# A change to a kernel

A Trainium2 kernel in Tile for eight cores. Each change is traced through the code before it is run; then its result is given, and at the end why.

## The inputs

From the reference program:

~~~python
kernel_name = 'mk_seq_preln_d1_jaxref_r8_4159b4'
~~~

The reference program's inputs, by name, type and shape, before any split over the cores:

~~~text
L0_attn_x: bfloat16 [8, 256, 256]
L0_attn_log_decay: bfloat16 [16]
L0_attn_Wq: bfloat16 [256, 256]
L0_attn_Wk: bfloat16 [256, 256]
L0_attn_Wv: bfloat16 [256, 256]
L0_attn_Wo: bfloat16 [256, 256]
L0_attn_Wg1: bfloat16 [256, 16]
L0_attn_Wg2: bfloat16 [16, 256]
L0_attn_norm_w: bfloat16 [256]
L0_ffn_router_w: bfloat16 [256, 8]
L0_ffn_gate_w: bfloat16 [8, 256, 512]
L0_ffn_up_w: bfloat16 [8, 256, 512]
L0_ffn_down_w: bfloat16 [8, 512, 256]
~~~

## The kernel

This version passes the check below.

~~~python
import concourse.bass as bass
from concourse import mybir
BF = mybir.dt.bfloat16
F32 = mybir.dt.float32
F16 = mybir.dt.float16
I32 = mybir.dt.int32
AF = mybir.ActivationFunctionType
ALU = mybir.AluOpType
AX = mybir.AxisListType
EPS = 1e-5
BIG = 16384.0
GROUP = [list(range(8))]
def input_shard_spec():
    return {"L0_attn_x": (("core_a", "core_b", "hbm"), None, None)}
def kernel(tc, ins, outs):
    nc = tc.nc
    V, S, G, T = nc.vector, nc.scalar, nc.gpsimd, nc.tensor
    out = outs[0]
    i = {k[3:]: v for k, v in ins.items()}
    with tc.sbuf_pool(name="sb", bufs=1) as sb, tc.psum_pool(name="ps", bufs=8) as pp, tc.manual_schedule():
        def st(shape, dt, name):
            return sb.tile(shape, dt, name=name)
        def pt(dt=F32):
            return pp.tile([128, 512 if dt == F32 else 1024], dt, name="ps", tag="ps")
        x = st([128, 2, 256], BF, "x")
        nc.sync.dma_start(out=x[:], in_=i["attn_x"][0].rearrange("(a p) d -> p a d", p=128))
        ldb = st([128, 16], BF, "ldb")
        nc.scalar.dma_start(out=ldb[:], in_=i["attn_log_decay"][:][None, :].broadcast_to([128, 16]))
        def wload(eng, name, cols):
            t = st([128, 2, cols], BF, "w_" + name)
            eng.dma_start(out=t[:], in_=i[name].rearrange("(k p) e -> p k e", p=128))
            return t
        wq = wload(nc.sync, "attn_Wq", 256)
        wk = wload(nc.sync, "attn_Wk", 256)
        wv = st([128, 2, 272], BF, "wv")
        nc.sync.dma_start(out=wv[:, :, 0:256], in_=i["attn_Wv"].rearrange("(k p) e -> p k e", p=128))
        nc.sync.dma_start(out=wv[:, :, 256:272], in_=i["attn_Wg1"].rearrange("(k p) e -> p k e", p=128))
        wg2 = st([48, 256], BF, "wg2")
        g1s = st([48, 256], BF, "g1s")
        G.memset(wg2[:], 0.0)
        G.memset(g1s[:], 0.0)
        for r in (0, 32):
            nc.sync.dma_start(out=wg2[r : r + 16, :], in_=i["attn_Wg2"][:, :])
        wo = wload(nc.sync, "attn_Wo", 256)
        rw = wload(nc.sync, "ffn_router_w", 8)
        nw16 = st([128, 2], BF, "nw16")
        nc.sync.dma_start(out=nw16[:], in_=i["attn_norm_w"].rearrange("(a p) -> p a", a=2))
        gw = st([128, 8, 2, 512], BF, "gw")
        uw = st([128, 8, 2, 512], BF, "uw")
        dw = st([128, 8, 4, 256], BF, "dw")
        for e in range(8):
            nc.sync.dma_start(out=gw[:, e], in_=i["ffn_gate_w"][e].rearrange("(k p) f -> p k f", p=128))
            nc.sync.dma_start(out=uw[:, e], in_=i["ffn_up_w"][e].rearrange("(k p) f -> p k f", p=128))
            nc.sync.dma_start(out=dw[:, e], in_=i["ffn_down_w"][e].rearrange("(k p) f -> p k f", p=128))
        small = dict(allow_small_or_imprecise_dtypes=True)
        onesb = st([128, 512], BF, "onesb")
        V.memset(onesb[:], 1.0)
        scr = st([128, 2], F32, "scr")
        V.memset(scr[:], 0.0)
        def table(func):
            S.activation(scr[:, 1:2], scr[:, 0:1], func)
        def warm(n, cols=512):
            p = pt()
            for _ in range(n):
                T.matmul(p[:, 0:cols], lhsT=onesb[:, 0:128], rhs=onesb[:, 0:cols], start=True, stop=True)
        table(AF.Exp)
        warm(3)
        onesf = st([128, 128], F32, "onesf")
        V.memset(onesf[:], 1.0)
        meanw = st([128, 128], BF, "meanw")
        V.memset(meanw[:], 1.0 / 256.0)
        blk = st([128, 8, 16], F32, "blk")
        V.memset(blk[:], 1.0)
        mhalf = st([128, 2], F32, "mhalf")
        V.memset(mhalf[:], -0.5)
        epst = st([128, 2], F32, "epst")
        V.memset(epst[:, 0:1], EPS)
        V.memset(epst[:, 1:2], EPS * 306.25)
        idb = st([128, 128], BF, "idb")
        G.affine_select(out=idb[:], in_=onesb[:, 0:128], pattern=[[-1, 128]], compare_op=ALU.is_equal, fill=0.0, base=0, channel_multiplier=1)
        dif = st([128, 32], F32, "dif")
        G.iota(dif[:], pattern=[[4, 32]], base=0, channel_multiplier=-1, **small)
        V.tensor_scalar(dif[:], dif[:], -3.0, None, ALU.max)
        c03 = st([128, 4], F32, "c03")
        G.iota(c03[:], pattern=[[1, 4]], base=0, channel_multiplier=0, **small)
        c41 = st([128, 32], F32, "c41")
        G.iota(c41[:], pattern=[[4, 32]], base=1, channel_multiplier=0, **small)
        for c, b in ((1, 0), (-1, 15)):
            G.affine_select(out=blk[:], in_=blk[:], pattern=[[-16 * c, 8], [0, 16]], compare_op=ALU.is_ge, fill=0.0, base=b, channel_multiplier=c)
        idf = st([128, 128], F32, "idf")
        ktz = st([128, 2, 8, 32], F32, "ktz")
        G.memset(ktz[:].rearrange("p a b c -> p (a b c)"), 0.0)
        G.affine_select(out=idf[:], in_=onesf[:], pattern=[[-1, 128]], compare_op=ALU.is_equal, fill=0.0, base=0, channel_multiplier=1)
        vz = st([128, 2, 2, 8, 32], F32, "vz")
        V.memset(vz[:].rearrange("p a b c d -> p (a b c d)"), 0.0)
        xt = st([128, 2, 256], BF, "xt")
        pxt = pt(BF)
        for k in range(2):
            for t in range(2):
                T.transpose(pxt[:, 256 * k + 128 * t : 256 * k + 128 * t + 128], x[:, t, 128 * k : 128 * k + 128], idb[:])
        S.copy(xt[:].rearrange("p a b -> p (a b)"), pxt[:, 0:512])
        def ln_var(srcs, nm):
            mv = st([128, 2, 2], F32, "mv" + nm)
            bs = [st([128, 6], F32, f"bs{nm}{t}") for t in range(2)]
            for t in range(2):
                V.bn_stats(bs[t][:], srcs[t])
            for t in range(2):
                V.bn_aggr(mv[:, t], bs[t][:])
            return mv
        mv1 = ln_var([x[:, 0], x[:, 1]], "1")
        rstd = st([128, 2], F32, "rstd")
        V.tensor_scalar(rstd[:], mv1[:, :, 1], EPS, None, ALU.add)
        ee = st([128, 648], F32, "ee")
        dpa = [ee[:, 0:256].rearrange("p (a b) -> p a b", a=8), ee[:, 320:576].rearrange("p (a b) -> p a b", a=8)]
        dqa = ee[:, 256:320].rearrange("p (a b) -> p a b", a=16)
        qa = ee[:, 576:640].rearrange("p (a b) -> p a b", a=2)
        qb = ee[:, 640:648].rearrange("p (a b) -> p a b", a=2)
        def outer(eng, dst, l, r):
            n, m = dst.shape[1], dst.shape[2]
            eng.tensor_tensor(dst, l.unsqueeze(2).broadcast_to([128, n, m]), r.unsqueeze(1).broadcast_to([128, n, m]), ALU.mult)
        ldm = st([128, 2, 8], F32, "ldm")
        ldc = st([128, 2], F32, "ldc")
        outer(G, dpa[0], ldb[:, 0:8], dif[:])
        G.tensor_tensor(ldm[:], ldb[:].rearrange("p (a b) -> p a b", a=2), blk[:, :, 0].unsqueeze(1).broadcast_to([128, 2, 8]), ALU.mult)
        outer(G, dqa, ldb[:], c03[:])
        G.tensor_tensor(rstd[:], rstd[:], mhalf[:], ALU.pow)
        S.activation(ee[:, 0:320], ee[:, 0:320], AF.Exp)
        outer(V, dpa[1], ldb[:, 8:16], dif[:])
        V.tensor_reduce(ldc[:], ldm[:], AX.X, ALU.add)
        outer(V, qa, ldc[:], c41[:])
        outer(V, qb, ldc[:], c03[:])
        S.activation(ee[:, 320:648], ee[:, 320:648], AF.Exp)
        warm(1)
        pmean = pt()
        for k in range(2):
            T.matmul(pmean[:, 0:256], lhsT=meanw[:], rhs=xt[:, k, :], start=(k == 0), stop=(k == 1))
        xc = st([128, 2, 256], F32, "xc")
        xhi = st([128, 2, 256], BF, "xhi")
        xlo = st([128, 2, 256], BF, "xlo")
        for k in range(2):
            V.tensor_tensor(xc[:, k], xt[:, k], pmean[:, 0:256], ALU.subtract)
            S.copy(xhi[:, k], xc[:, k])
        for k in range(2):
            V.tensor_tensor(xlo[:, k], xc[:, k], xhi[:, k], ALU.subtract)
        table(AF.Silu)
        warm(2)
        pR = pt()
        rb = st([128, 256], F32, "rb")
        for t in range(2):
            T.matmul(pR[:, 128 * t : 128 * t + 128], lhsT=rstd[:, t : t + 1].broadcast_to([128, 128]), rhs=idf[:], start=True, stop=True)
        V.tensor_copy(rb[:], pR[:, 0:256])
        par = st([128, 2], F32, "par")
        V.tensor_reduce(par[:, 0:1], blk[:, 0::2, 0:1].rearrange("p a b -> p (a b)"), AX.X, ALU.add)
        V.tensor_reduce(par[:, 1:2], blk[:, 1::2, 0:1].rearrange("p a b -> p (a b)"), AX.X, ALU.add)
        pq = [pt(), pt()]
        pk = [pt(), pt()]
        def proj_qk(h):
            n = 0
            for k in range(2):
                for xx in (xhi, xlo):
                    for dst, w in ((pq[h], wq), (pk[h], wk)):
                        T.matmul(dst[:, 0:256], lhsT=w[:, k, 128 * h : 128 * h + 128], rhs=xx[:, k, :], start=(n == 0), stop=(n == 3))
                    n += 1
        def proj_tok(dst, w, t):
            n = 0
            for k in range(2):
                for xx in (xhi, xlo):
                    T.matmul(dst, lhsT=xx[:, k, 128 * t : 128 * t + 128], rhs=w[:, k, :], start=(n == 0), stop=(n == 3))
                    n += 1
        proj_qk(0)
        proj_qk(1)
        qT = st([128, 2, 256], F32, "qT")
        ks = st([128, 2, 256], F32, "ks")
        kTm = [st([128, 2, 256], F32, f"kT{j}") for j in range(2)]
        def scale_qk(h):
            V.tensor_tensor(qT[:, h], pq[h][:, 0:256], rb[:], ALU.mult)
            V.tensor_tensor(ks[:, h], pk[h][:, 0:256], rb[:], ALU.mult)
        def silu_qk(h):
            S.activation(qT[:, h], qT[:, h], AF.Silu)
            for j in range(2):
                S.activation(kTm[j][:, h], ks[:, h], AF.Silu, scale=par[:, j : j + 1])
        dm = st([128, 16, 128], F32, "dm")
        def dm_mul(eng, g):
            eng.tensor_tensor(
                dm[:, 2 * g : 2 * g + 2].rearrange("p h (a b) -> p h a b", b=4),
                dpa[g // 4][:, 2 * (g % 4) : 2 * (g % 4) + 2].unsqueeze(3).broadcast_to([128, 2, 32, 4]),
                dqa[:, 2 * g : 2 * g + 2].unsqueeze(2).broadcast_to([128, 2, 32, 4]),
                ALU.mult,
            )
        def dm_sel(g):
            G.affine_select(out=dm[:, 2 * g : 2 * g + 2], in_=dm[:, 2 * g : 2 * g + 2], pattern=[[0, 2], [1, 128]], compare_op=ALU.is_ge, fill=0.0, base=0, channel_multiplier=-1)
        for g in range(4):
            dm_mul(G, g)
            dm_sel(g)
        scale_qk(0)
        silu_qk(0)
        scale_qk(1)
        silu_qk(1)
        for g in range(4, 8):
            dm_mul(V, g)
            dm_sel(g)
        pv = [pt(), pt()]
        proj_tok(pv[0][:, 0:272], wv, 0)
        scd = st([128, 16, 2, 128], F32, "scd")
        sc = {}
        def scores(h):
            sc[h] = [pt() for _ in range(4)]
            for j in range(2):
                for t in range(2):
                    for g in range(4):
                        T.matmul(
                            sc[h][g][:, 256 * j + 128 * t : 256 * j + 128 * t + 128],
                            lhsT=kTm[j][32 * g : 32 * g + 32, h, 128 * t : 128 * t + 128],
                            rhs=qT[32 * g : 32 * g + 32, h, 128 * t : 128 * t + 128],
                            start=True, stop=True, tile_position=(32 * g, 0),
                        )
        def decay(h, g, how):
            hd = 8 * h + 2 * g
            dmb = dm[:, hd : hd + 2].unsqueeze(2).broadcast_to([128, 2, 2, 128])
            s4 = sc[h][g][:].rearrange("p (j a b) -> p j a b", j=2, a=2)
            if how == "copy":
                S.copy(scd[:, hd : hd + 2], s4)
            elif how == "pool":
                G.tensor_tensor(scd[:, hd : hd + 2], scd[:, hd : hd + 2], dmb, ALU.mult)
            else:
                V.tensor_tensor(scd[:, hd : hd + 2], s4, dmb, ALU.mult)
        rx = st([128, 2, 272], BF, "rx")
        ro = st([128, 2, 264], F32, "ro")
        woT = st([128, 2, 256], BF, "woT")
        rcf = st([128, 2, 8], F32, "rcf")
        rm = st([128, 8], F32, "rm")
        blks = st([128, 8], F32, "blks")
        nwh = st([128, 2], F32, "nwh")
        og = st([128, 2, 256], F32, "og")
        sq = st([128, 2, 256], F32, "sq")
        on = st([128, 2, 256], F32, "on")
        rr = st([128, 2, 16], F32, "rr")
        rre = st([128, 2, 16, 16], F32, "rre")
        po = {}
        def o_T(h, *tt):
            if 0 in tt:
                po[h] = pt()
            for t in tt:
                if t == 1:
                    for g in range(4):
                        gs = slice(32 * g, 32 * g + 32)
                        T.matmul(po[h][gs, 128:256], lhsT=smk[gs, 32 * h : 32 * h + 32], rhs=qdT[gs, h], start=True, stop=False, tile_position=(32 * g, 32 * g), skip_group_check=True)
                for j in range(2):
                    for g in range(4):
                        T.matmul(
                            po[h][32 * g : 32 * g + 32, 128 * t : 128 * t + 128],
                            lhsT=vz[:, t, j, 4 * h + g, :],
                            rhs=scd[:, 8 * h + 2 * g + j, t],
                            start=(t == 0 and j == 0), stop=(j == 1), tile_position=(0, 32 * g), skip_group_check=True,
                        )
        def gate_o(h):
            V.scalar_tensor_tensor(og[:, h], th[:, 256 * h : 256 * h + 256], 1.0, po[h][:, 0:256], ALU.add, ALU.mult)
            S.activation(sq[:, h], og[:, h], AF.Square)
        def rms(h):
            pms = pt()
            for t in range(2):
                T.matmul(pms[:, 8 * t : 8 * t + 8], lhsT=sq[:, h, 128 * t : 128 * t + 128], rhs=blks[:], start=True, stop=True)
            V.tensor_scalar(rr[:, h], pms[:, 0:16], EPS, None, ALU.add)
            V.reciprocal(rr[:, h], rr[:, h])
            S.activation(rre[:, h], rr[:, h].unsqueeze(2).broadcast_to([128, 16, 16]), AF.Sqrt)
        def norm_o(h):
            prb = pt()
            for t in range(2):
                T.transpose(prb[:, 128 * t : 128 * t + 128], rre[:, h, 8 * t : 8 * t + 8].rearrange("p a b -> p (a b)"), idf[:])
            V.scalar_tensor_tensor(on[:, h], og[:, h], nwh[:, h : h + 1], prb[:, 0:256], ALU.mult, ALU.mult)
        def project(t, h):
            ts = slice(128 * t, 128 * t + 128)
            T.matmul(px[t][:, 0:264], lhsT=on[:, h, ts], rhs=ro[:, h, :], start=False, stop=(h == 1))
        scores(0)
        decay(0, 3, "copy")
        proj_tok(pv[1][:, 0:272], wv, 1)
        pkt = pt()
        proj_tok(pkt[:, 0:256], wk, 0)
        pr = pt()
        for k in range(2):
            T.matmul(pr[:, 0:8], lhsT=onesb[:, 0:128], rhs=rw[:, k, :], start=(k == 0), stop=(k == 1))
        decay(0, 0, "dve")
        g1 = st([128, 2, 16], F32, "g1")
        ktok = st([128, 16, 16], F32, "ktok")
        def silu_v(t):
            vv = pv[t][:, 0:256].rearrange("p (a j c) -> p j a c", a=8, j=2)
            for j in range(2):
                S.activation(vz[:, t, j, :, 16 * j : 16 * j + 16], vv[:, j], AF.Silu, scale=rstd[:, t : t + 1])
            S.activation(g1[:, t], pv[t][:, 256:272], AF.Copy, scale=rstd[:, t : t + 1])
        silu_v(0)
        S.activation(ktok[:], pkt[:, 0:256].rearrange("p (a b) -> p a b", a=16), AF.Silu, scale=rstd[:, 0:1])
        S.activation(rm[:], pr[:, 0:8], AF.Copy, scale=1.0 / 256.0)
        silu_v(1)
        decay(0, 1, "dve")
        decay(0, 2, "dve")
        decay(0, 3, "pool")
        scores(1)
        for j in range(2):
            V.tensor_tensor(ktz[:, j, :, 16 * j : 16 * j + 16], ktok[:, j::2, :], dm[:, j::2, 127:128].broadcast_to([128, 8, 16]), ALU.mult)
        qd = st([128, 2, 128], F32, "qd")
        G.tensor_tensor(
            qd[:].rearrange("p h (a b) -> p h a b", b=4), qa.unsqueeze(3).broadcast_to([128, 2, 32, 4]), qb.unsqueeze(2).broadcast_to([128, 2, 32, 4]), ALU.mult
        )
        pg1 = pt()
        for t in range(2):
            T.transpose(pg1[0:16, 128 * t : 128 * t + 128], g1[:, t], idf[:])
        S.copy(g1s[0:16], pg1[0:16, 0:256])
        decay(1, 3, "copy")
        decay(1, 0, "dve")
        V.tensor_tensor(g1s[32:48], pg1[0:16, 0:256], g1s[0:16], ALU.subtract)
        pkv = pt()
        for h in range(2):
            for g in range(4):
                for j in range(2):
                    T.matmul(
                        pkv[32 * g : 32 * g + 32, 32 * h : 32 * h + 32], lhsT=ktz[:, j, 4 * h + g, :], rhs=vz[:, 0, j, 4 * h + g, :],
                        start=(j == 0), stop=(j == 1), tile_position=(0, 32 * g), skip_group_check=True,
                    )
        smk = st([128, 64], F32, "smk")
        S.copy(smk[:], pkv[:, 0:64])
        o_T(0, 0)
        pg = pt()
        th = st([128, 512], F32, "th")
        for h in range(2):
            T.matmul(pg[:, 256 * h : 256 * h + 256], lhsT=wg2[:, 128 * h : 128 * h + 128], rhs=g1s[:], start=True, stop=True)
        S.activation(th[:], pg[:], AF.Tanh, scale=0.5)
        table(AF.Sqrt)
        qdT = st([128, 2, 128], F32, "qdT")
        V.tensor_tensor(qdT[:], qT[:, :, 128:256], qd[:], ALU.mult)
        decay(1, 3, "pool")
        decay(1, 1, "dve")
        decay(1, 2, "dve")
        G.memset(rx[:, 0, 128:256], 0.0)
        G.memset(rx[:, 1, 0:128], 0.0)
        G.tensor_copy(rx[:, 0, 0:128], idb[:])
        G.tensor_copy(rx[:, 1, 128:256], idb[:])
        G.tensor_tensor(rcf[:], rw[:], rm[:].unsqueeze(1).broadcast_to([128, 2, 8]), ALU.subtract)
        G.tensor_copy(rx[:, :, 256:264], rcf[:])
        G.tensor_tensor(rx[:, :, 264:272], rcf[:], rx[:, :, 256:264], ALU.subtract)
        G.tensor_copy(ro[:, :, 0:256], wo[:])
        o_T(0, 1)
        gate_o(0)
        pw = pt(BF)
        for e in range(2):
            for d in range(2):
                T.transpose(pw[:, 256 * e + 128 * d : 256 * e + 128 * d + 128], wo[:, d, 128 * e : 128 * e + 128], idb[:])
        o_T(1, 0, 1)
        S.copy(woT[:].rearrange("p a b -> p (a b)"), pw[:, 0:512])
        V.tensor_scalar(blks[:], blk[:, :, 0], 1.0 / 64.0, None, ALU.mult)
        V.tensor_scalar(nwh[:], nw16[:], 0.5, None, ALU.mult)
        gate_o(1)
        w8 = st([128, 8], F32, "w8")
        G.iota(w8[:], pattern=[[-1, 8]], base=8, channel_multiplier=0, **small)
        ut = st([128, 128], BF, "ut")
        G.affine_select(out=ut[:], in_=onesb[:, 0:128], pattern=[[1, 128]], compare_op=ALU.is_gt, fill=0.0, base=0, channel_multiplier=-1)
        eb = st([128, 8], BF, "eb")
        G.iota(eb[:], pattern=[[256, 8]], base=0, channel_multiplier=0, **small)
        G.affine_select(out=eb[:], in_=eb[:], pattern=[[0, 8]], compare_op=ALU.is_equal, fill=0.0, base=0, channel_multiplier=1)
        iov = st([128, 8, 64], F16, "iov")
        G.iota(iov[:], pattern=[[256, 8], [1, 64]], base=0, channel_multiplier=0, **small)
        thr = st([128, 8, 3], F32, "thr")
        G.iota(thr[:], pattern=[[0, 8], [64, 3]], base=64, channel_multiplier=0, **small)
        ovv = st([128, 8, 3], F32, "ovv")
        G.iota(ovv[:], pattern=[[256, 8], [64, 3]], base=64 - int(BIG), channel_multiplier=0, **small)
        ove = st([128, 8, 3], F32, "ove")
        G.iota(ove[:], pattern=[[1, 8], [0, 3]], base=0, channel_multiplier=0, **small)
        one24 = st([128, 24], F32, "one24")
        G.memset(one24[:], 1.0)
        rms(0)
        pwr = pt()
        for d in range(2):
            n = 0
            for e in range(2):
                for j in range(2):
                    T.matmul(pwr[:, 8 * d : 8 * d + 8], lhsT=woT[:, e, 128 * d : 128 * d + 128], rhs=rx[:, e, 256 + 8 * j : 264 + 8 * j], start=(n == 0), stop=(n == 3))
                    n += 1
        V.tensor_copy(ro[:, :, 256:264], pwr[:, 0:16].rearrange("p (d e) -> p d e", d=2))
        px = [pt(), pt()]
        for t in range(2):
            ts = slice(128 * t, 128 * t + 128)
            for k in range(2):
                T.matmul(px[t][:, 0:264], lhsT=xt[:, k, ts], rhs=rx[:, k, 0:264], start=(k == 0), stop=False)
                T.matmul(px[t][:, 256:264], lhsT=xt[:, k, ts], rhs=rx[:, k, 264:272], start=False, stop=(k == 1), skip_group_check=True)
        rms(1)
        norm_o(0)
        warm(4, 256)
        for t in range(2):
            project(t, 0)
        norm_o(1)
        warm(4, 256)
        for t in range(2):
            project(t, 1)
        mxz = st([128, 2], F32, "mxz")
        for t in range(2):
            V.tensor_reduce(mxz[:, t : t + 1], px[t][:, 256:264], AX.X, ALU.max)
        mv2 = ln_var([px[0][:, 0:256], px[1][:, 0:256]], "2")
        sd = st([128, 2], F32, "sd")
        sd17 = st([128, 2], F32, "sd17")
        S.activation(sd17[:], mv2[:, :, 1], AF.Sqrt, scale=306.25, bias=epst[:, 1:2])
        S.activation(sd[:], mv2[:, :, 1], AF.Sqrt, bias=epst[:, 0:1])
        table(AF.Silu)
        warm(7, 256)
        mc = st([128, 2], F32, "mc")
        V.tensor_tensor(mc[:], mxz[:], sd17[:], ALU.min)
        t8 = st([128, 2, 8], F32, "t8")
        wm = st([128, 2], F32, "wm")
        oh = st([128, 2, 8], BF, "oh")
        for t in range(2):
            V.scalar_tensor_tensor(t8[:, t], px[t][:, 256:264], mc[:, t : t + 1], w8[:], ALU.is_ge, ALU.mult)
        rstd2 = st([128, 2], F32, "rstd2")
        V.reciprocal(rstd2[:], sd[:])
        V.tensor_reduce(wm[:], t8[:], AX.X, ALU.max)
        nb2 = st([128, 2], F32, "nb2")
        V.scalar_tensor_tensor(nb2[:], mv2[:, :, 0], -1.0, rstd2[:], ALU.mult, ALU.mult)
        for t in range(2):
            V.tensor_scalar(oh[:, t], w8[:], wm[:, t : t + 1], None, ALU.is_equal)
        hb = st([128, 2, 256], BF, "hb")
        x1 = st([128, 2, 256], F32, "x1")
        for t in range(2):
            S.activation(hb[:, t], px[t][:, 0:256], AF.Identity, scale=rstd2[:, t : t + 1], bias=nb2[:, t : t + 1])
        pc = pt()
        for t in range(2):
            c = pc[:, 8 * t : 8 * t + 8]
            T.matmul(c, lhsT=onesb[:, 0:128], rhs=eb[:], start=True, stop=False)
            if t == 1:
                T.matmul(c, lhsT=onesb[:, 0:128], rhs=oh[:, 0], start=False, stop=False)
            T.matmul(c, lhsT=ut[:], rhs=oh[:, t], start=False, stop=True)
        for t in range(2):
            T.matmul(pc[:, 16:24], lhsT=onesb[:, 0:128], rhs=oh[:, t], start=(t == 0), stop=(t == 1))
        warm(4, 256)
        sl = st([128, 2], F32, "sl")
        tr = st([128, 2, 8], F32, "tr")
        for t in range(2):
            V.scalar_tensor_tensor(tr[:, t], pc[:, 8 * t : 8 * t + 8], 0.0, oh[:, t], ALU.add, ALU.mult, accum_out=sl[:, t : t + 1])
        pm = st([128, 2, 704], BF, "pm")
        for t in range(2):
            V.tensor_scalar(pm[:, t, 0:512], iov[:].rearrange("p a b -> p (a b)"), sl[:, t : t + 1], None, ALU.is_equal)
        fl = st([128, 24], F32, "fl")
        V.tensor_tensor(fl[:].rearrange("p (e r) -> p e r", r=3), pc[:, 16:24].unsqueeze(2).broadcast_to([128, 8, 3]), thr[:], ALU.is_gt)
        xs = st([128, 2, 704], BF, "xs")
        def dispatch(c0, c1):
            w = c1 - c0
            p = pt()
            for d in range(2):
                for t in range(2):
                    T.matmul(p[:, 256 * d : 256 * d + w], lhsT=hb[:, t, 128 * d : 128 * d + 128], rhs=pm[:, t, c0:c1], start=(t == 0), stop=(t == 1))
            S.copy(xs[:, 0, c0:c1], p[:, 0:w])
            V.tensor_copy(xs[:, 1, c0:c1], p[:, 256 : 256 + w])
        pmT = st([128, 7, 256], BF, "pmT")
        page = [(128 * k, 128) for k in range(4)] + [(512 + 64 * c, 64) for c in range(3)]
        def transposes(ks):
            p = pt(BF)
            for q, k in enumerate(ks):
                s0, w = page[k]
                for t in range(2):
                    T.transpose(p[0:w, 256 * q + 128 * t : 256 * q + 128 * t + 128], pm[:, t, s0 : s0 + w], idb[:])
            w = page[ks[0]][1]
            V.tensor_copy(pmT[0:w, ks[0] : ks[-1] + 1].rearrange("p a b -> p (a b)"), p[0:w, 0 : 256 * len(ks)])
        ob = st([128, 3], F32, "ob")
        oe = st([128, 3], F32, "oe")
        oei = st([128, 4], I32, "oei")
        t24 = st([128, 6, 24], F32, "t24")
        rk = st([128, 24], F32, "rk")
        gk = st([128, 24], F32, "gk")
        so = st([128, 2, 3], F32, "so")
        def find(c):
            V.scalar_tensor_tensor(t24[:, 3 + c], gk[:], float(c + 1), ove[:].rearrange("p e r -> p (e r)"), ALU.is_equal, ALU.mult, accum_out=oe[:, c : c + 1])
            V.scalar_tensor_tensor(t24[:, c], gk[:], float(c + 1), ovv[:].rearrange("p e r -> p (e r)"), ALU.is_equal, ALU.mult, accum_out=ob[:, c : c + 1])
        def place(c):
            for t in range(2):
                V.tensor_scalar(so[:, t, c : c + 1], ob[:, c : c + 1], -1.0, sl[:, t : t + 1], ALU.mult, ALU.add)
            V.tensor_scalar(so[:, :, c], so[:, :, c], -BIG, None, ALU.add)
            for t in range(2):
                V.tensor_scalar(pm[:, t, 512 + 64 * c : 576 + 64 * c], iov[:, 0, :], so[:, t, c : c + 1], None, ALU.is_equal)
        dispatch(0, 256)
        V.tensor_tensor_scan(rk[:], one24[:], fl[:], 0.0, ALU.mult, ALU.add)
        dispatch(256, 512)
        V.tensor_tensor(gk[:], rk[:], fl[:], ALU.mult)
        find(0)
        V.tensor_copy(oei[:, 0:1], oe[:, 0:1])
        transposes([0, 1, 2, 3])
        place(0)
        er = nc.sync.value_load(oei[0:1, 0:1], min_val=0, max_val=7)
        gwo = st([128, 2, 512], BF, "gwo")
        uwo = st([128, 2, 512], BF, "uwo")
        dwo = st([128, 4, 256], BF, "dwo")
        for dst, w in ((gwo, gw), (uwo, uw), (dwo, dw)):
            nc.sync.dma_start(out=dst[:].rearrange("p a b -> p (a b)"), in_=w[:, bass.ds(er, 1)].rearrange("p e a b -> p (e a b)"))
        ys = st([128, 7, 256], BF, "ys")
        def wsel(w, wo_, e):
            return w[:, e] if isinstance(e, int) else wo_[:] if e is None else w[:, bass.ds(e, 1)].rearrange("p e a b -> p (e a) b")
        def gate_up(k, experts):
            pgt = pt()
            pup = pt()
            for dst, w, wo_ in ((pgt, gw, gwo), (pup, uw, uwo)):
                for j, e in enumerate(experts):
                    for m in range(4):
                        for kk in range(2):
                            T.matmul(dst[:, 256 * j + 64 * m : 256 * j + 64 * m + 64], lhsT=wsel(w, wo_, e)[:, kk, 128 * m : 128 * m + 128], rhs=xs[:, kk, page[k][0] + 64 * j : page[k][0] + 64 * j + 64], start=(kk == 0), stop=(kk == 1))
            return pgt, pup
        def act_gate(pgu, n):
            sg = sb.tile([128, 512], BF, name="sg", tag="sg", bufs=3)
            S.activation(sg[:, 0:n], pgu[0][:, 0:n], AF.Silu)
            return sg
        def mul_up(pgu, sg, n):
            hh = sb.tile([128, 512], BF, name="hh", tag="hh", bufs=3)
            V.tensor_tensor(hh[:, 0:n], pgu[1][:, 0:n], sg[:, 0:n], ALU.mult)
            return hh
        def down(k, experts, hh):
            py = pt()
            for m in range(4):
                for j, e in enumerate(experts):
                    T.matmul(py[64 * j : 64 * j + 64, 0:256], lhsT=hh[:, 256 * j + 64 * m : 256 * j + 64 * m + 64], rhs=wsel(dw, dwo, e)[:, m, :], start=(m == 0), stop=(m == 3), tile_position=(0, 64 * j), skip_group_check=True)
            w = 64 * len(experts)
            S.copy(ys[0:w, k], py[0:w, 0:256])
        chunks = [[2 * k, 2 * k + 1] for k in range(4)] + [[None]]
        gu, sg, hh = {}, {}, {}
        def up(k):
            gu[k] = gate_up(k, chunks[k])
            sg[k] = act_gate(gu[k], 256 * len(chunks[k]))
        def mul(k):
            hh[k] = mul_up(gu[k], sg[k], 256 * len(chunks[k]))
        pf = []
        def combine(k):
            w = page[k][1]
            if not pf:
                pf.extend([pt(), pt()])
            for t in range(2):
                T.matmul(pf[t][:, 0:256], lhsT=pmT[0:w, k, 128 * t : 128 * t + 128], rhs=ys[0:w, k], start=(k == 0), stop=(k == 4))
        pb = st([128, 2], F32, "pb")
        up(0)
        up(1)
        for t in range(2):
            S.copy(x1[:, t], px[t][:, 0:256])
        mul(0)
        dispatch(512, 576)
        transposes([4])
        down(0, chunks[0], hh[0])
        up(2)
        mul(1)
        V.tensor_tensor(pb[:], mc[:], rstd2[:], ALU.mult)
        down(1, chunks[1], hh[1])
        S.activation(pb[:], pb[:], AF.Tanh, scale=0.5)
        up(3)
        mul(2)
        V.tensor_scalar(pb[:], pb[:], 0.5, 0.5, ALU.mult, ALU.add)
        down(2, chunks[2], hh[2])
        up(4)
        mul(3)
        combine(0)
        combine(1)
        down(3, chunks[3], hh[3])
        mul(4)
        combine(2)
        down(4, chunks[4], hh[4])
        combine(3)
        combine(4)
        ob_t = [st([128, 256], BF, f"ob_t{t}") for t in range(2)]
        every = [st([128, 8, 256], BF, f"every{t}") for t in range(2)]
        for t in range(2):
            V.scalar_tensor_tensor(ob_t[t][:], pf[t][:, 0:256], pb[:, t : t + 1], x1[:, t], ALU.mult, ALU.add)
        with tc.collective(replica_groups=GROUP, shared_outs=[every[0][:], every[1][:]], sems=2) as cc:
            recv = cc.sems
            for t in range(2):
                cc.remote_dma_broadcast_einops(every[t][:], ob_t[t][:], remote_sem=recv[t], repeat="R p f -> S p R f")
            for t in range(2):
                cc.wait_inc(recv[t], 16, acquire=[every[t][:]])
                (nc.sync if t == 0 else nc.scalar).dma_start(out=out.rearrange("r (a p) d -> p a r d", p=128)[:, t], in_=every[t][:])
~~~

## The check

Each version is built for the chip and then run in the instruction-level simulator with its race detector on. The run must end, and the outputs must be finite and agree with the reference within bounds. A version can fail by a data race, a semaphore race, a deadlock, NaN or inf, wrong values, a read of memory that it has not written, or a refusal by the build. The simulator fills memory that was never written with NaN and refuses most reads of bytes that still belong to an earlier tile. Tile gives a tile its slot at its first write; tiles of one tag take their slots in the order in which the code first writes them, while other ready work may be reordered; a deadlock over slots is found when the kernel is built.

## Change 1, to the kernel above

~~~diff
--- before.py
+++ after.py
@@ -478,6 +478,7 @@
         V.tensor_tensor(gk[:], rk[:], fl[:], ALU.mult)
         find(0)
         V.tensor_copy(oei[:, 0:1], oe[:, 0:1])
+        V.tensor_copy(oei[:, 3:4], rk[:, 23:24])
         transposes([0, 1, 2, 3])
         place(0)
         er = nc.sync.value_load(oei[0:1, 0:1], min_val=0, max_val=7)
@@ -555,6 +556,24 @@
         down(4, chunks[4], hh[4])
         combine(3)
         combine(4)
+        many = nc.values_load(oei[0:1, 3:4], engines=(mybir.EngineType.PE, mybir.EngineType.Activation, mybir.EngineType.DVE), min_val=0, max_val=3)
+        with tc.If(many > 1):
+            for c in (1, 2):
+                find(c)
+                V.tensor_copy(oei[:, c : c + 1], oe[:, c : c + 1])
+                place(c)
+            for c in (1, 2):
+                dispatch(512 + 64 * c, 576 + 64 * c)
+                transposes([4 + c])
+                e1 = nc.tensor.value_load(oei[0:1, c : c + 1], min_val=0, max_val=7)
+                p2 = gate_up(4 + c, [e1])
+                h2 = mul_up(p2, act_gate(p2, 256), 256)
+                down(4 + c, [e1], h2)
+            for t in range(2):
+                p = pt()
+                for c in (1, 2):
+                    T.matmul(p[:, 0:256], lhsT=pmT[0:64, 4 + c, 128 * t : 128 * t + 128], rhs=ys[0:64, 4 + c], start=(c == 1), stop=(c == 2))
+                V.scalar_tensor_tensor(x1[:, t], p[:, 0:256], pb[:, t : t + 1], x1[:, t], ALU.mult, ALU.add)
         ob_t = [st([128, 256], BF, f"ob_t{t}") for t in range(2)]
         every = [st([128, 8, 256], BF, f"every{t}") for t in range(2)]
         for t in range(2):
~~~

### Trace

1. The diff by hunk.
 - Hunk 1 adds `V.tensor_copy(oei[:, 3:4], rk[:, 23:24])`: DVE, column 3 of the I32 tile `oei` of width 4, source F32 `rk`.
 - Hunk 2 adds `nc.values_load(oei[0:1, 3:4], engines=(PE, Activation, DVE), min_val=0, max_val=3)` and a `tc.If(many > 1)`. Its body touches `t24`, `oe`, `ob`, `oei[:, 1:3]`, `so`, `pm[:, :, 576:704]`, `xs[:, :, 576:704]`, `pmT[0:64, 5:7]`, `ys[0:64, 5:7]`, `x1`, and new tiles of tags `ps`, `sg`, `hh`. It sits between `combine(4)` and the write of `ob_t`.

2. Who writes `rk[:, 23]` before the copy? `V.tensor_tensor_scan(rk[:], one24[:], fl[:], 0.0, ALU.mult, ALU.add)` gives state = 1*state + fl, so column 23 is the sum of all 24 flags. It runs two DVE statements before `find(0)`, with `one24` set by G.memset and `fl` by the DVE `is_gt`. The source is written, and DVE allows an F32 to I32 copy, as the column 0 copy shows in form.

3. Can the value leave 0..3? Column `16:24` of `pc` counts tokens per expert: `oh` is an equality against the maximum of `t8`, whose entries are distinct values of `w8` (8..1) or 0. At least one logit passes `is_ge` against `mc` = min(max, sd17), so exactly one entry of `oh` per token is 1. Counts sum to 256. Flags are count > 64, > 128, > 192. One expert with 256 gives 3; 65+65+65+61 also gives 3; four experts above 64 would need 260 tokens. The bound 3 holds.

4. Does the added write to `oei` disturb `er`? `nc.sync.value_load(oei[0:1, 0:1])` comes later in the code and reads column 0. Column 3 is disjoint. At worst the tracker makes the load wait for one more DVE instruction, which precedes it and depends on nothing that SP issues after the load. No cycle.

5. Which engines have instructions inside the If? `find` and `place`: V only. The `oei` copy: V. `dispatch`: T, S, V. `transposes`: T, V. `nc.tensor.value_load`: PE. `gate_up`: T. `act_gate`: S. `mul_up`: V. `down`: T, S. The final loop: T and V. No G and no sync instruction occurs, so PE, ACT and DVE cover the body, matching the engines that load `many`.

6. Trip c=1 of the first loop. `find(1)` writes `t24[:, 4]` and `t24[:, 1]`, `oe[:, 1]`, `ob[:, 1]`; it reads `gk`, `ove`, `ovv`, none rewritten since. `place(1)` writes `so[:, t, 1]` and `pm[:, t, 576:640]`. Trip c=2: `t24[:, 5]` of 6, `so[:, t, 2]` of 3, `pm[:, t, 640:704]` of 704. All within bounds.
 `gk` = running rank times flag: the nonzero entries are 1, 2, 3 once each, so c+1 = 2 and 3 pick at most one entry.

7. What if the total is 2? Then for c=2 no flag matches: `oe`=0, `ob`=0, so `so` = -0 + sl - 16384. `sl` is 256*e plus a position, below 2048, so `so` is negative and matches no `iov[:, 0, :]` in 0..63. The page is all zeros, the expert is 0, its hidden values are silu(0)*0, and `ys` is zero. Harmless and finite. For a match, `ovv` = 256e + 64r + 64 - 16384, so `so` = sl - 256e - 64(r+1), the offset in the page. Correct.

8. Trip c=1 of the second loop. `dispatch(576, 640)`: w=64, a PSUM tile with groups at columns 0:64 and 256:320 of one bank. They are issued one after the other: d=0 opens and closes before d=1 opens, so the bit clearing by `start` cuts no open group. `S.copy` and `V.tensor_copy` both read this bank: could they collide? The Trainium skill's PSUM page makes concurrent ACT and DVE reads of one bank a collision. Tile's language rules serialize any same-bank pair of two engines within a tensor, so the two reads are ordered.
 `transposes([5])`: `page[5]` = (576, 64), writing `p[0:64, 0:256]`, then `pmT[0:64, 5:6]`. Fits 7. For c=2, (640, 64) and `pmT[0:64, 6:7]`.

9. Register expert. `e1` is loaded on `nc.tensor` from `oei[0:1, c]`, written by DVE in the first loop, before it. It is used only by `wsel` in `lhsT` of `gate_up` and in `rhs` of `down`, both PE. `w[:, bass.ds(e, 1)]` of [128, 8, 2, 512] becomes [128, 2, 512] after the merge, then `[:, kk, 128m:128m+128]`. For `dw`, [128, 4, 256] indexed `[:, m, :]`. The partition dimension is static, bounds are 0..7, and the value is an expert index below 8.

10. `gate_up(5, [e1])`: columns 64m..64m+64 for m=0..3, so 0:256 of each tile; xs offset 576 + 0. `act_gate` and `mul_up` with n=256 read exactly those. `down`: `py[0:64, 0:256]`, tile position (0, 0), four accumulating steps with j=0 only. `ys[0:64, 5]` is written before the last loop reads it. `ys` partitions 0:64 and `pmT` partitions 0:64 agree as matmul contraction K=64.

11. PSUM slots: is there a deadlock? Entering the block, `pf[0]` and `pf[1]` stay live because they are read by the `ob_t` lines after it. `px` had its last read in `S.copy(x1...)`, and the chunk tiles end in `up`, `mul` and `down`. Six of eight slots can be freed. Per trip the tiles are dispatch 1, transposes 1, gate_up 2, down 1; each reader follows at once in code. Then two `p` tiles. Twelve first writes rotate over six slots, each waiting only on an earlier reader. `sg` and `hh` have three slots, used sequentially. No cycle.

12. The final loop. `p` accumulates c=1 (start) and c=2 (stop) in one bank. `x1 = p*pb + x1` is elementwise in place on DVE, with one PSUM input, a pointer scalar `pb` and SBUF `x1`. `pb` took its last write at the DVE `0.5, 0.5` line. After the block `pf*pb + x1` gives the sum of both parts. If the branch is skipped, `x1` keeps the ACT copy, written before.

13. Does a skipped branch leave a counter short, so `ob_t` or the collective hangs? Tile owns the semaphores and documents the conditional as one discrete unit; no manual wait sits inside it. The code that balances the two paths is not printed. The only manual semaphores, `recv`, come later and are untouched. If the drawn input has at most one overflow page, the branch is not taken and the arithmetic equals that of the earlier version; with more, the body computes the missing pages.

14. SBUF: no new tile tags or larger shapes, so no growth.

15. Weighing: no fault closed against the code. The riskiest new access is the register-indexed weight read inside the conditional, closed by `nc.tensor.value_load(oei[0:1, c : c + 1], min_val=0, max_val=7)` on the engine that uses it. The residual risk is the builder's handling of a three-engine conditional with slots crossing it. The forecast is a pass.

Verdict before the run: it passes the check (chance of passing: 84 in 100).

### Result

The version deadlocked.

~~~text
concourse.bass_interp.DeadlockException: Deadlock detected!
Tile ps_956 (needed by I-939, BassTileConditionalBlock from kernel.py::560) is waiting for a slot of tag 'ps' (without tag= or offset=, a tile's tag is its name) of pool 'ps' (bufs=8); only 2 of that tag's slots are held (by ps_897, ps_898), but this control-flow block can't start until as many are free as its body uses.
If the tiles on a line above must be live at the same time, raise bufs= for their tag or give some of them another tag.
Core 0, ins I-1064, InstTensorScalarPtr from kernel.py::580 deadlocked waiting for instruction I-1055, InstTensorScalarPtr from kernel.py::576 to complete in instruction I-1064
Core 0, ins I-1064, InstTensorScalarPtr from kernel.py::580 deadlocked waiting for instruction I-939, BassTileConditionalBlock from kernel.py::560 to start in instruction I-1064
Core 0, ins I-1065, InstTensorScalarPtr from kernel.py::580 deadlocked waiting for instruction I-1059, InstTensorScalarPtr from kernel.py::576 to complete in instruction I-1065
Core 0, ins I-1065, InstTensorScalarPtr from kernel.py::580 deadlocked waiting for instruction I-1064, InstTensorScalarPtr from kernel.py::580 to start in instruction I-1065
Core 0, ins I-1069, InstRemoteDMABroadcastHostgenTriggerAnt from kernel.py::584 deadlocked waiting for instruction I-1064, InstTensorScalarPtr from kernel.py::580 to complete in instruction I-1069
Core 0, ins I-1070, InstRemoteDMABroadcastHostgenTriggerAnt from kernel.py::584 deadlocked waiting for instruction I-1065, InstTensorScalarPtr from kernel.py::580 to complete in instruction I-1070
Core 0, ins I-1070, InstRemoteDMABroadcastHostgenTriggerAnt from kernel.py::584 deadlocked waiting for instruction I-1069, InstRemoteDMABroadcastHostgenTriggerAnt from kernel.py::584 to start in instruction I-1070
[cut]
~~~

## Trying a fix

The message says that the conditional I-939 cannot start until tag `ps` has as many free slots as its body uses. `ps_897` and `ps_898` hold two of eight; they are likely `pf`, read after the block, so six remain. Each trip calls `pt()` once in `dispatch`, once in `transposes`, twice in `gate_up` and once in `down`: five, ten over both trips. The final loop adds two, so the body uses twelve, more even than all eight slots. Step 11 let these twelve rotate over six slots, but the demand is checked against the free slots at the start. The line that sets it off is the single `with tc.If(many > 1):` around everything. The `ob_t` lines and the broadcasts only wait behind it; the message is cut there. A repair that leaves these two held in tag `ps` must keep each block at six or fewer tiles of that tag. One conditional per page and one for the final addition need five, five and two; raising `bufs` cannot help, because PSUM has eight banks.

~~~diff
--- before.py
+++ after.py
@@ -558,10 +558,9 @@
         combine(4)
         many = nc.values_load(oei[0:1, 3:4], engines=(mybir.EngineType.PE, mybir.EngineType.Activation, mybir.EngineType.DVE), min_val=0, max_val=3)
-        with tc.If(many > 1):
-            for c in (1, 2):
+        for c in (1, 2):
+            with tc.If(many > 1):
                 find(c)
                 V.tensor_copy(oei[:, c : c + 1], oe[:, c : c + 1])
                 place(c)
-            for c in (1, 2):
                 dispatch(512 + 64 * c, 576 + 64 * c)
                 transposes([4 + c])
@@ -570,4 +569,5 @@
                 h2 = mul_up(p2, act_gate(p2, 256), 256)
                 down(4 + c, [e1], h2)
+        with tc.If(many > 1):
             for t in range(2):
                 p = pt()
~~~

Each page block asks for five `ps` slots and the last for two, against six free beside `pf`, and a finished block returns its slots. `sg` and `hh` need one of three each. All three conditions read the same unchanged `many`, so `ys` is written whenever it is read. New risks are data carried from one conditional to the next, reuse of the condition's registers, and a fault in the body that the deadlock hid. The slot arithmetic is firm, so a pass is likely. Chance of passing: 82 in 100.

The patched version passed the check.

The pass confirms that blocks of five, five and two `ps` tiles can start beside `pf`; it does not show whether the branch was taken, and the patched version was not run on a chip. For the check the patch cures the fault: every added computation stays. It puts the two pages and the final addition in separate conditionals, and tests `many` three times. No printed line shows another place to mend; `sg` and `hh` stayed within their three slots.

## Why change 1 failed

The deciding rule comes from the message: while other tiles of a tag are held across it, a control-flow block starts only when that tag has as many free slots as the body takes new tiles. Slots that the body's own readers would release do not reduce that demand. Before the change nothing stood in a conditional, so each `pt()` tile waited only for one slot, and earlier readers released slots while the kernel ran on. With everything in one conditional that rotation no longer counts.

On a chip. The build stops while the instructions are being ordered, so no program exists and nothing reaches a chip.

The trace in hindsight. Step 11 went wrong. It counted correctly, twelve first writes against six free slots, then closed with "Twelve first writes rotate over six slots, each waiting only on an earlier reader." It assumed that slots freed inside the block count for the block, as they do in straight-line code. Step 13 called the conditional "one discrete unit" but did not apply that to slots, and step 15 left "slots crossing it" as a residual risk without testing it. The patched version keeps the same twelve calls and passes with them in three blocks.

A small slip in step 2: between the scan and `find(0)` stand the `V.tensor_copy` of `dispatch(256, 512)` and the `gk` multiply, so the scan is three DVE statements before it, not two. The conclusion there stands. The value arguments of steps 3, 6 and 7 agree with the code.

To carry over. When code that allocates tiles moves into a Tile conditional block while tiles that its body does not use stay held in a tag, count every tile its body takes from that tag, add the tiles held across the block, and compare the sum with `bufs`; slots freed inside the body then do not count.
